# A change to a kernel

A Trainium2 kernel in raw Bass. Each change is traced through the code before it is run; then its result is given, and at the end why.

## The inputs

From the reference program:

~~~python
kernel_name = 'mk_flamingo_gated_d2_seqx_r4_9062c3'
~~~

The reference program's inputs, by name, type and shape:

~~~text
x: float32 [4, 512, 512]
ctx_1024: float32 [4, 512, 256]
g_xattn: float32 [2]
g_ffn: float32 [2]
L0_xattn_in_proj_w: float32 [512, 256]
L0_xattn_conv_w: float32 [512, 4]
L0_xattn_conv_b: float32 [512]
L0_xattn_x_proj_w: float32 [48, 512]
L0_xattn_dt_proj_w: float32 [512, 16]
L0_xattn_dt_proj_b: float32 [512]
L0_xattn_A_log: float32 [512, 16]
L0_xattn_D: float32 [512]
L0_ffn_gate_w: float32 [8, 512]
L0_ffn_w1: float32 [8, 512, 2048]
L0_ffn_b1: float32 [8, 2048]
L0_ffn_w2: float32 [8, 2048, 512]
L0_ffn_b2: float32 [8, 512]
L1_xattn_in_proj_w: float32 [512, 256]
L1_xattn_conv_w: float32 [512, 1, 4]
L1_xattn_conv_b: float32 [512]
L1_xattn_x_proj_w: float32 [48, 512]
L1_xattn_dt_proj_w: float32 [512, 16]
L1_xattn_dt_proj_b: float32 [512]
L1_xattn_A_log: float32 [512, 16]
L1_xattn_D: float32 [512]
L1_ffn_W1: float32 [2048, 512]
L1_ffn_W2: float32 [512, 2048]
L1_ffn_W3: float32 [2048, 512]
~~~

## The kernel

This version passes the check below. Parts that the changes do not touch are left out, as marked.

~~~python
from contextlib import ExitStack
import numpy as np
import concourse.bass as bass
from concourse import mybir
P = 128
NB, L, DM = 4, 512, 512
DC, DI, DS, DR, TAPS = 256, 512, 16, 16, 4
E, F = 8, 2048
ET = DI // P
TT = L // P
TILES = NB * TT
NC = 4
CH = DS // NC
KC = DC // P
KD = DM // P
FG = 512
FT = FG // P
NG = F // FG
HB = NB // 2
HTOK = HB * L
HTILES = HTOK // P
P_W, P_CB, P_DB, P_D, P_AL = 0, TAPS, TAPS + 1, TAPS + 2, TAPS + 3
NPAR = TAPS + 3 + DS
EPS = 1e-5
S_X, S_W, S_H = 256.0, 256.0, 64.0
N_SCALE = float(S_W / np.sqrt(F))
# ... lines 27 to 29 left out
ALU = mybir.AluOpType
ACT = mybir.ActivationFunctionType
AX = mybir.AxisListType
class Chain:
    def __init__(self, eng, sem):
        self.eng, self.sem, self.base, self.n, self.outer = eng, sem, 0, 0, []
    def step(self, ins):
        ins.then_inc(self.sem, 1)
        self.n += 1
    def join(self):
        self.eng.wait_ge(self.sem, self.base + self.n)
    def link(self, ins):
        self.step(ins)
        self.join()
    def enter(self, i, per):
        self.outer.append((self.base, self.n))
        self.base, self.n = self.base + self.n + i * per, 0
    def leave(self, per, count):
        assert self.n == per, f"the body marks {self.n}, not {per}"
        self.base, self.n = self.outer.pop()
        self.n += per * count
def build(nc, d):
    ctx = ExitStack()
    sb = lambda name, shape, dt=F32: ctx.enter_context(nc.sbuf_tensor(name, shape, dt))
    sem = lambda name: ctx.enter_context(nc.semaphore(name))
    bank = [ctx.enter_context(nc.psum_tensor(f"bank{i}", [P, 512], F32)) for i in range(8)]
# ... lines 56 to 63 left out
    par = [sb(f"par{l}", [P, ET, NPAR]) for l in range(2)]
# ... lines 65 to 84 left out
    onec = sb("onec", [P, 1])
# ... lines 86 to 93 left out
    l4, q4 = dA[:, 0], dA[:, 1]
    hd = pool[:, 10432:10432 + P]
    bcf = bc[:, :, :, :].rearrange("p a n t -> p (a n t)")
    wv = v(bcf, 0, 16 * DM, "p (h d) -> p h d", h=16)
    wz = v(bcf, 16 * DM, 16 * DM, "p (h d) -> p h d", h=16)
    zg = v(pt[:, :, :, :].rearrange("p s a t -> p (s a t)"), 0, TT * L, "p (t d) -> p t d", t=TT)
    stx = v(pool, 11264, 2 * CH * L, "p (s n t) -> p s n t", s=2, n=CH)
    stA = lambda c: st[:, c] if c < 2 else stx[:, c - 2]
    zt = v(pool, 1024, 2 * L, "p (s t) -> p s t", s=2)
    ctxb = v(pool, 0, KC * L, "p (k t) -> p k t", k=KC)
    u1 = v(pool, 5120, ET * L, "p (e t) -> p e t", e=ET)
    l1, q1, e1, r1 = (v(pool, o, 2 * L, "p (s t) -> p s t", s=2) for o in (2048, 3072, 7168, 8192))
    xTf = v(pool, 12288, 2 * KD * P, "p (s k t) -> p s k t", s=2, k=KD)
    logit = v(pool, 13312, TILES * E, "p (t e) -> p t e", t=TILES)
    lwork = v(pool, 13440, TILES * E, "p (t e) -> p t e", t=TILES)
    ones = pool[:, 13568:13568 + P]
    half = lambda o, n: pool[:, o:o + n // 2].bitcast(F16)
    xT = half(0, 2 * KD * HTOK).rearrange("p (a k t) -> p a k t", a=2, k=KD)
    w1g = half(4096, 2 * KD * FG).rearrange("p (a k f) -> p a k f", a=2, k=KD)
    w2g = half(6144, 2 * FT * DM).rearrange("p (a k f) -> p a k f", a=2, k=FT)
    hT = half(8192, 4 * FT * L).rearrange("p (a s f t) -> p a s f t", a=2, s=2, f=FT)
# ... lines 115 to 130 left out
    two = lambda name: [sem(f"{name}{l}") for l in range(2)]
    dma_w = two("dma_w")
    xin = two("xin")
    tap_last = two("tap_last")
    conv = two("conv")
    u_ready = two("u_ready")
    xdbl = two("xdbl")
    xd_ready = two("xd_ready")
    dtraw = two("dtraw")
    soft = two("soft")
    prep_ready = two("prep_ready")
    xd_out = two("xd_out")
    u_out = two("u_out")
    dd_out = two("dd_out")
    butterfly, had_mm, had_hi, had_lo = sem("butterfly"), sem("had_mm"), sem("had_hi"), sem("had_lo")
    had_out = two("had_out")
    slots = lambda name: [[sem(f"{name}{l}{s}") for s in range(2)] if l or name == "pt_in" else [] for l in range(2)]
    pt_in = slots("pt_in")
    bc_in = [sem(f"bc_in{c}") for c in range(NC)]
    dA_ready = slots("dA_ready")
    dA_free = slots("dA_free")
    bx_ready = slots("bx_ready")
    p_ready = slots("p_ready")
    st_free = slots("st_free")
    a_exp, a_bx, a_scan, a_p = sem("a_exp"), sem("a_bx"), sem("a_scan"), sem("a_p")
    a_summed = sem("a_summed")
# ... lines 157 to 160 left out
    y1_out = two("y1_out")
# ... lines 162 to 170 left out
    h_full, hid_hi, hid_lo = sem("h_full"), sem("hid_hi"), sem("hid_lo")
    up_done, down_done, evac_done = sem("up_done"), sem("down_done"), sem("evac_done")
    g_stats, g_std, g_norm, g_z = sem("g_stats"), sem("g_std"), sem("g_norm"), sem("g_z")
    y1_in, g_gated, g_turned, g_added = sem("y1_in"), sem("g_gated"), sem("g_turned"), sem("g_added")
    g_xturned, g_xhi, g_xT = sem("g_xturned"), sem("g_xhi"), sem("g_xT")
    cw_in, cw2_in = sem("cw_in"), sem("cw2_in")
    cw_hi, cw_lo = sem("cw_hi"), sem("cw_lo")
    c_up, c_sg, c_full, c_hi, c_lo, c_down, c_evac = (sem(x) for x in ("c_up", "c_sg", "c_full", "c_hi", "c_lo", "c_down", "c_evac"))
    out_sem = sem("out_sem")
    CR_BANK, CR_ONE, CR_TWO, CR_ST, CR_UP, CR_HID, CR_DOWN, CR_EV, CR_RING = ET, 1, 2, 3, 2 * FT, FT, 2 * TT, 3 * TT, NC
    opening = [(s, CR_BANK) for s in conv] + [(s, CR_RING) for s in (a_bx, a_p, a_summed)] + [(a_scan, CR_TWO), (soft[1], CR_TWO), (prep_ready[1], CR_TWO), (xin[1], CR_ONE),
               (y_gated, CR_TWO), (z_out, CR_ONE), (y_added, CR_TWO), (up_done, CR_UP), (h_full, CR_HID), (hid_lo, CR_TWO),
               (w1_lo, CR_ONE), (w2_lo, CR_ONE), (cw_lo, CR_ONE),
               (down_done, CR_DOWN), (evac_done, CR_EV), (b2_used, CR_ONE), (g_added, CR_BANK), (g_xT, CR_BANK),
               (c_up, CR_UP), (c_full, CR_TWO), (c_lo, CR_TWO), (c_down, CR_DOWN), (c_evac, CR_EV)]
    opening += [(s, CR_ONE) for g in (soft[:1], xd_out, u_out, dd_out, prep_ready[:1], y1_out, had_out) for s in g]
    opening += [(unit_done, CR_TWO)]
    opening += [(s, n) for g, n in ((dA_free, CR_ONE), (p_ready, CR_TWO), (st_free, CR_ST)) for l in g for s in l]
    block = ctx.enter_context(nc.Block())
    ENGINES = 5
    def end_phase(eng, k):
        eng.drain().then_inc(phase, 1)
        eng.wait_ge(phase, ENGINES * k)
    def hold(eng):
        eng.sem_inc(held, 1)
    flat = lambda ap: ap.rearrange("p n t -> p (n t)")
# ... lines 197 to 200 left out
    def _(sp):
# ... lines 202 to 204 left out
        def weights(l):
            sp.dma_start(inw, d[f"inw{l}"].rearrange("(k p) e -> p k e", p=P)).then_inc(dma_w[l], 16)
            sp.dma_start(xpw, d[f"xpw{l}"].rearrange("(k p) m -> p k m", p=P)).then_inc(dma_w[l], 16)
            sp.dma_start(dtw[32:48, :], d[f"dtw{l}"]).then_inc(dma_w[l], 16)
        weights(0)
        for l in range(2):
            sp.dma_start(par[l][:, :, :], d[f"par{l}"].rearrange("p (e n) -> p e n", e=ET)).then_inc(dma_par, 16)
        sp.dma_start(gates[:, :], d["gates"].to_broadcast([P, 4])).then_inc(dma_par, 16)
        sp.dma_start(iota[:, :], d["iota"].to_broadcast([P, E])).then_inc(dma_par, 16)
# ... lines 214 to 218 left out
        with sp.Fori(0, NB) as b:
            sp.wait_ge(z_ready, b + 1)
            sp.dma_start(d["z"][bass.ds(b, 1)].rearrange("o t p d -> p (o t) d"), zg).then_inc(z_out, 16)
            sp.wait_ge(xd_ready[0], b + 1)
            sp.dma_start(d["bc0"][bass.ds(b, 1)].rearrange("o n t -> (o n) t"), xd[0:32, :]).then_inc(xd_out[0], 16)
            sp.wait_ge(u_ready[0], ET * b + ET)
            sp.dma_start(d["prep0"][bass.ds(b, 1), 0].rearrange("o e p t -> p (o e) t"),
                         u4[:, bass.ds(b % 2, 1)].rearrange("p o e t -> p (o e) t")).then_inc(u_out[0], 16)
            sp.wait_ge(prep_ready[0], b + 1 + CR_ONE)
            sp.dma_start(d["prep0"][bass.ds(b, 1), 1].rearrange("o e p t -> p (o e) t"), l4).then_inc(dd_out[0], 16)
            sp.dma_start(d["prep0"][bass.ds(b, 1), 2].rearrange("o e p t -> p (o e) t"), q4).then_inc(dd_out[0], 16)
        sp.wait_ge(dtraw[0], ET * NB)
        weights(1)
        for h in range(4):
            sp.wait_ge(had_lo, 4 * h + 4)
            for a in range(2):
                sp.dma_start(d["w2h"][a, 4 * h * P:4 * h * P + 4 * P].rearrange("(h p) d -> p h d", p=P), w2s[:, h % 2, :, a]).then_inc(had_out[h % 2], 16)
        sp.wait_ge(xd_out[0], 16 * NB + CR_ONE)
        sp.wait_ge(u_out[0], 16 * NB + CR_ONE)
        sp.wait_ge(dd_out[0], 32 * NB + CR_ONE)
        sp.wait_ge(z_out, 16 * NB + CR_ONE)
        for s in range(2):
            sp.wait_ge(had_out[s], 32 * 2 + CR_ONE)
        sp.wait_ge(dma_x, 16)
        end_phase(sp, 1)
        def load(b, et):
            sp.wait_ge(y_gated, ET * b + et - 2 + 1 + CR_TWO)
            sp.dma_start(pt[:, et % 2], d["prep0"][bass.ds(b, 1), :, et].rearrange("o a p t -> p (o a) t")).then_inc(pt_in[0][et % 2], 16)
            sp.dma_start(zt[:, et % 2, :], d["z"][bass.ds(b, 1), et].rearrange("o p t -> p (o t)")).then_inc(pt_in[0][et % 2], 16)
        def spread(b, a, c, done):
            src = d["bc0"][bass.ds(b, 1), DS * a + CH * c:DS * a + CH * c + CH, :].rearrange("o n t -> o (n t)")
            sp.dma_start(flat(bc[:, a, CH * c:CH * c + CH, :]), src.to_broadcast([P, CH * L])).then_inc(done[c], 16)
        with sp.Fori(0, NB) as b:
            load(b, 0)
            sp.wait_ge(xin[1], ET * b + CR_ONE)
            sp.dma_start(ctxb, d["ctxT"].rearrange("(k p) t -> p k t", p=P)[:, :, bass.ds(b * L, L)]).then_inc(ctx_in, 16)
            for c in range(NC):
                n = NC * ET * (b - 1) + NC * (ET - 1) + c + 1
                sp.wait_ge(a_bx, n + CR_RING)
                spread(b, 0, c, a_b_in)
                sp.wait_ge(a_p, n + CR_RING)
                spread(b, 1, c, a_c_in)
            load(b, 1)
            load(b, 2)
            sp.wait_ge(u_ready[1], ET * b + ET)
            sp.dma_start(d["prep1"][bass.ds(b, 1), 0].rearrange("o e p t -> p (o e) t"), u1).then_inc(u_out[1], 16)
            sp.wait_ge(xd_ready[1], b + 1)
            sp.dma_start(d["bc1"][bass.ds(b, 1)].rearrange("o n t -> (o n) t"), xd[0:32, :]).then_inc(xd_out[1], 16)
            load(b, 3)
        sp.wait_ge(xd_out[1], 16 * NB + CR_ONE)
        sp.wait_ge(u_out[1], 16 * NB + CR_ONE)
        sp.wait_ge(dd_out[1], 64 * NB + CR_ONE)
        end_phase(sp, 2)
        def unit_load(b, et):
            sp.wait_ge(st_free[1][1], 8 * b + 2 * (et - 2) + 2 + CR_ST)
            sp.dma_start(pt[:, et % 2], d["prep1"][bass.ds(b, 1), :, et].rearrange("o a p t -> p (o a) t")).then_inc(pt_in[1][et % 2], 16)
        def bc_load(b, c):
            sp.wait_ge(p_ready[1][c % 2], 8 * (b - 1) + 2 * (ET - 1) + c // 2 + 1 + CR_TWO)
            for a in range(2):
                src = d["bc1"][bass.ds(b, 1), DS * a + CH * c:DS * a + CH * c + CH, :].rearrange("o n t -> o (n t)")
                sp.dma_start(flat(bc[:, a, CH * c:CH * c + CH, :]), src.to_broadcast([P, CH * L])).then_inc(bc_in[c], 16)
        for hf in range(2):
            sp.wait_ge(xT_ready, HTILES * hf + HTILES)
# ... lines 282 to 288 left out
        with sp.Fori(0, 2) as hf:
            sp.wait_ge(up_done, 64 * hf + CR_UP)
            for a in range(2):
                sp.dma_start(xT[:, a], d["xT"][bass.ds(hf, 1), a].rearrange("o (k p) t -> p (o k) t", p=P)).then_inc(xT_in, 16)
            with sp.Fori(0, 2) as i:
                e = sp.value_load(d["sel"][0:1, bass.ds(i, 1)], min_val=0, max_val=E - 1)
                j = 2 * hf + i
                sp.wait_ge(hid_lo, 32 * j + CR_TWO)
                sp.dma_start(b1s[:, :], d["b1"][bass.ds(e, 1)].rearrange("o p f -> p (o f)")).then_inc(b1_in, 16)
                sp.dma_start(b2b, d["b2"][bass.ds(e, 1)].to_broadcast([P, DM])).then_inc(b2_in, 16)
                for k in range(NG):
# ... lines 300 to 308 left out
                    if k == 0:
                        bc_load(j, 2)
                        bc_load(j, 3)
                    sp.wait_ge(st_free[1][1], 2 * w + CR_ST)
                    sp.dma_start(one(d["y1"][bass.ds(w, 1)].rearrange("o p t -> p o t")), yt[:, (k - 1) % 2, :]).then_inc(y1_out[(k - 1) % 2], 16)
        sp.wait_ge(st_free[1][1], 2 * NB * ET + CR_ST)
        sp.dma_start(d["y1"][NB * ET], yt[:, 1, :]).then_inc(y1_out[1], 16)
        sp.wait_ge(y1_out[0], 16 * 8 + CR_ONE)
        sp.wait_ge(y1_out[1], 16 * 9 + CR_ONE)
        end_phase(sp, 4)
        with sp.Fori(0, NB) as b:
            sp.wait_ge(g_added, ET * b + CR_BANK)
            sp.dma_start(y1b, d["y1"][bass.ds(ET * b + 1, ET)].rearrange("e p t -> p e t")).then_inc(y1_in, 16)
        end_phase(sp, 5)
        with sp.Fori(0, 2) as hf:
            for g in range(NG):
# ... lines 325 to 327 left out
                sp.dma_start(stage3, d["W3T"][:, g * FG:g * FG + FG].rearrange("(k p) f -> p k f", p=P)).then_inc(cw_in, 16)
                sp.wait_ge(c_down, 8 * w + CR_DOWN)
                for a in range(2):
                    sp.dma_start(w2g[:, a], d["w2h"][a, g * FG:g * FG + FG].rearrange("(k p) f -> p k f", p=P)).then_inc(cw2_in, 16)
# ... lines 332 to 335 left out
    def _(pe):
        mm = nc.tensor.matmul
        pe.wait_ge(dma_ctx, 16)
        def in_proj(b):
            for et in range(ET):
                pe.wait_ge(conv[0], ET * b + et + 1)
                for k in range(KC):
                    last = mm(bank[et][:, :], inw[:, k, et * P:et * P + P], ctxT[:, k, bass.ds(b * L, L)],
                              start=(k == 0), stop=(k == KC - 1))
                last.then_inc(xin[0], 1)
        def x_proj(b):
            pe.wait_ge(soft[0], b + CR_ONE)
            for k in range(ET):
                pe.wait_ge(u_ready[0], ET * b + k + 1)
                last = mm(bank[4][0:48, :], xpw[:, k, :], u_of(b, k), start=(k == 0), stop=(k == ET - 1))
            last.then_inc(xdbl[0], 1)
        def dt_proj(b):
            pe.wait_ge(xd_ready[0], b + 1)
            for et in range(ET):
                mm(bank[4 + et][:, :], dtw[32:48, et * P:et * P + P], xd[32:48, :], start=True, stop=True).then_inc(dtraw[0], 1)
# ... lines 356 to 364 left out
        pe.wait_ge(butterfly, 1)
        pe.wait_ge(conv[0], ET * NB + CR_BANK)
        for h in range(16):
            if h >= 4:
# ... lines 369 to 371 left out
        def turn(bk, src, done):
            for k in range(4):
                last = nc.tensor.transpose(bk[:, k * P:k * P + P], src[:, k * P:k * P + P], ident[:, :])
            last.then_inc(done, 1)
        def reduce_chunk(b, et, c):
            pe.wait_ge(a_p, NC * (ET * b + et) + c + 1 + CR_RING)
            for n in range(CH):
                last = mm(bank[et % 2][:, :], ident[:, :], stA(c)[:, n, :], start=(c == 0 and n == 0), stop=(c == NC - 1 and n == CH - 1))
            last.then_inc(a_summed, 1)
        def turn_unit(b, et):
            pe.wait_ge(y_gated, ET * b + et + 1 + CR_TWO)
            pe.wait_ge(y_added, ET * b + et - 2 + 1 + CR_TWO)
            turn(bank[2 + et % 2], yt[:, et % 2, :], y_turned)
        def in_proj1(b):
            pe.wait_ge(ctx_in, 16 * b + 16)
            for et in range(ET):
                pe.wait_ge(soft[1], 2 * (b - 1) + et // 2 + 1 + CR_TWO)
                for k in range(KC):
                    last = mm(bank[4 + et][:, :], inw[:, k, et * P:et * P + P], ctxb[:, k, :], start=(k == 0), stop=(k == KC - 1))
                last.then_inc(xin[1], 1)
        def x_proj1(b):
            pe.wait_ge(conv[1], ET * b + 1 + CR_BANK)
            for k in range(ET):
                pe.wait_ge(u_ready[1], ET * b + k + 1)
                last = mm(bank[4][0:48, :], xpw[:, k, :], u1[:, k, :], start=(k == 0), stop=(k == ET - 1))
            last.then_inc(xdbl[1], 1)
        def dt_proj1(b):
            pe.wait_ge(xd_ready[1], b + 1)
            for et in range(ET):
                mm(bank[4 + et][:, :], dtw[32:48, et * P:et * P + P], xd[32:48, :], start=True, stop=True).then_inc(dtraw[1], 1)
        def scan_sums(b, first):
            for et in range(ET):
                pe.wait_ge(unit_done, ET * b + et - 2 + 1 + CR_TWO)
                if et == 0:
                    in_proj1(b)
                reduce_chunk(b, et, 0)
                if et == 1:
                    x_proj1(b)
                reduce_chunk(b, et, 1)
                if et == 1:
                    dt_proj1(b)
                if et:
                    turn_unit(b, et - 1)
                elif not first:
                    turn_unit(b - 1, ET - 1)
                reduce_chunk(b, et, 2)
                reduce_chunk(b, et, 3)
        pe.wait_ge(dma_w[1], 48)
        scan_sums(0, True)
        with pe.Fori(0, NB - 1) as b:
            scan_sums(b + 1, False)
        turn_unit(NB - 1, ET - 1)
        end_phase(pe, 2)
        for t in range(TILES):
            pe.wait_ge(ln_done, 4 + t // TT + 1)
            if t >= 2:
# ... lines 428 to 437 left out
        def mm3(out, wt, tok, first, last_k):
            for m, (a, b) in enumerate(((0, 0), (0, 1), (1, 0))):
                ins = mm(out, wt[a], tok[b], start=(first and m == 0), stop=(last_k and m == 2))
            return ins
        with pe.Fori(0, 2) as hf:
            pe.wait_ge(xT_in, 32 * hf + 32)
            hold(pe)
            with pe.Fori(0, 2) as i:
                for k in range(NG):
                    w = 4 * (2 * hf + i) + k
                    pe.wait_ge(w1_lo, w + 1 + CR_ONE)
                    for g in range(2):
                        for f in range(FT):
                            pe.wait_ge(h_full, 8 * w + 4 * g + f - 4 + 1 + CR_HID)
                            for kd in range(KD):
                                last = mm3(bank[f][:, :], [w1g[:, a, kd, f * P:f * P + P] for a in range(2)],
# ... lines 454 to 456 left out
                    for g in range(2):
                        pe.wait_ge(hid_lo, 8 * w + 4 * g + FT + CR_TWO)
                        for t in range(TT):
                            pe.wait_ge(evac_done, 8 * w + 4 * g + t - 4 + 1 + CR_EV)
                            for f in range(FT):
                                last = mm3(bank[4 + t][:, :], [hT[:, a, g, f, t * P:t * P + P] for a in range(2)],
# ... lines 463 to 465 left out
        with pe.Fori(0, NB) as b:
            pe.wait_ge(g_gated, b + 1)
            for et in range(ET):
                pe.wait_ge(g_added, ET * b + et - 4 + 1 + CR_BANK)
                turn(bank[et], st[:, 1, et, :], g_turned)
            pe.wait_ge(g_norm, 2 * b + 2)
            for t in range(TT):
                pe.wait_ge(g_xT, TT * b + t - 4 + 1 + CR_BANK)
                turn(bank[4 + t], st[:, 0, t, :], g_xturned)
        end_phase(pe, 5)
        with pe.Fori(0, 2) as hf:
            for gi in range(NG):
                w = NG * hf + gi
                pe.wait_ge(cw_lo, w + 1 + CR_ONE)
                for g in range(2):
                    for f in range(FT):
                        pe.wait_ge(c_full, 8 * w + 4 * g + f - 2 + 1 + CR_TWO)
                        for m, wt in enumerate((w1g, w3g)):
                            for kd in range(KD):
# ... lines 485 to 489 left out
                for g in range(2):
                    pe.wait_ge(c_lo, 8 * w + 4 * g + FT + CR_TWO)
                    for t in range(TT):
                        pe.wait_ge(c_evac, 8 * w + 4 * g + t - 4 + 1 + CR_EV)
                        for f in range(FT):
                            last = mm3(bank[4 + t][:, :], [hT[:, a, g, f, t * P:t * P + P] for a in range(2)],
# ... lines 496 to 498 left out
    def _(act):
        A = nc.scalar.activation
        own = Chain(act, act_own)
# ... lines 502 to 507 left out
        def std(stats, done, n):
            act.wait_ge(stats, n)
            A(rstd[:, :], mv[:, :, 1], ACT.Sqrt, bias=epsc[:, 0:1]).then_inc(done, 1)
        def last_taps(b):
            for et in range(ET):
                act.wait_ge(xin[0], ET * b + et + 1)
                A(u_of(b, et), bank[et][:, :], ACT.Identity, bias=par[0][:, et, P_CB:P_CB + 1],
                  scale=par[0][:, et, P_W + TAPS - 1:P_W + TAPS]).then_inc(tap_last[0], 1)
        def silu_u(b):
            for et in range(ET):
                act.wait_ge(conv[0], ET * b + et + 1 + CR_BANK)
                hold(act)
                A(u_of(b, et), u_of(b, et), ACT.Silu).then_inc(u_ready[0], 1)
        def silu_z(b):
            act.wait_ge(ln_done, b + 1)
            A(flat(zg), flat(zg), ACT.Silu).then_inc(z_ready, 1)
        def copy_xd(b):
            act.wait_ge(xdbl[0], b + 1)
            act.wait_ge(xd_out[0], 16 * b + CR_ONE)
            A(xd[0:48, :], bank[4][0:48, :], ACT.Copy).then_inc(xd_ready[0], 1)
        def softplus(b):
            act.wait_ge(prep_ready[0], b + CR_ONE)
            for et in range(ET):
                act.wait_ge(dtraw[0], ET * b + et + 1)
                A(r4[:, et, :], bank[4 + et][:, :], ACT.Relu, bias=par[0][:, et, P_DB:P_DB + 1])
                ab = A(e4[:, et, :], bank[4 + et][:, :], ACT.Abs, bias=par[0][:, et, P_DB:P_DB + 1])
            own.link(ab)
            own.link(A(e4, e4, ACT.Exp, scale=-1.0))
            act.wait_ge(dd_out[0], 32 * b + CR_ONE)
            A(l4, e4, ACT.Ln, bias=onec[:, 0:1]).then_inc(soft[0], 1)
        last_taps(0)
        silu_u(0)
        with act.Fori(0, NB - 1) as b:
            own.enter(b, 2)
            copy_xd(b)
            std(ln_stats, ln_std, b + 1)
            act.wait_ge(u_out[0], 16 * b + CR_ONE)
            act.wait_ge(prep_ready[0], b + CR_ONE)
            last_taps(b + 1)
            softplus(b)
# ... lines 548 to 554 left out
        for h in range(16):
            act.wait_ge(had_mm, h + 1)
            if h >= 8 and h % 4 == 0:
                act.wait_ge(had_out[h // 4 % 2], 32 + CR_ONE)
            A(w2s[:, h // 4 % 2, h % 4, 0], bank[h % 4][:, :], ACT.Copy, scale=N_SCALE).then_inc(had_hi, 1)
        end_phase(act, 1)
        def exp_chunk(slot, delta, l, et, c):
            for n in range(CH):
                last = A(dA[:, slot, n, 1:], delta, ACT.Exp, scale=negA[l][:, et, CH * c + n:CH * c + n + 1])
            return last
        def exps0(b, et, c):
            if c == 0:
                act.wait_ge(pt_in[0][et % 2], 32 * (2 * b + et // 2) + 32)
            act.wait_ge(a_scan, NC * (ET * b + et) + c - 2 + 1 + CR_TWO)
            exp_chunk(c % 2, pt[:, et % 2, 1, 1:], 0, et, c).then_inc(a_exp, 1)
        def exps(b, et, c):
            s, m = c % 2, 8 * b + 2 * et + c // 2
            if c == 0:
                act.wait_ge(pt_in[1][et % 2], 16 * (2 * b + et // 2) + 16)
            act.wait_ge(dA_free[1][s], m + CR_ONE)
            exp_chunk(s, pt[:, et % 2, 1, 1:], 1, et, c).then_inc(dA_ready[1][s], 1)
        def last_taps1(b):
            act.wait_ge(u_out[1], 16 * b + CR_ONE)
            act.wait_ge(prep_ready[1], 2 * b + CR_TWO)
            for et in range(ET):
                act.wait_ge(xin[1], ET * b + et + 1 + CR_ONE)
                A(u1[:, et, :], bank[4 + et][:, :], ACT.Identity, bias=par[1][:, et, P_CB:P_CB + 1],
                  scale=par[1][:, et, P_W + TAPS - 1:P_W + TAPS]).then_inc(tap_last[1], 1)
        def silu1(b):
            for et in range(ET):
                act.wait_ge(conv[1], ET * b + et + 1 + CR_BANK)
                A(u1[:, et, :], u1[:, et, :], ACT.Silu).then_inc(u_ready[1], 1)
        def soft1(b, h):
            act.wait_ge(prep_ready[1], 2 * b + h + CR_TWO)
            act.wait_ge(dd_out[1], 64 * b + 32 * h + CR_ONE)
            for s in range(2):
                et = 2 * h + s
                act.wait_ge(dtraw[1], ET * b + et + 1)
                A(r1[:, s, :], bank[4 + et][:, :], ACT.Relu, bias=par[1][:, et, P_DB:P_DB + 1])
                ab = A(e1[:, s, :], bank[4 + et][:, :], ACT.Abs, bias=par[1][:, et, P_DB:P_DB + 1])
            own.link(ab)
            own.link(A(flat(e1), flat(e1), ACT.Exp, scale=-1.0))
            A(flat(l1), flat(e1), ACT.Ln, bias=onec[:, 0:1]).then_inc(soft[1], 1)
        def store1(b, h):
            act.wait_ge(prep_ready[1], 2 * b + h + 1 + CR_TWO)
            for a, part in enumerate((l1, q1)):
                act.dma_start(d["prep1"][bass.ds(b, 1), 1 + a, 2 * h:2 * h + 2].rearrange("o e p t -> p (o e) t"), part).then_inc(dd_out[1], 16)
        act.wait_ge(dA_zero, 1)
        with act.Fori(0, NB) as b:
            own.enter(b, 4)
            for et in range(ET):
                exps0(b, et, 0)
                if et == 3:
                    soft1(b, 1)
                exps0(b, et, 1)
                if et == 0:
                    last_taps1(b)
                if et == 1:
                    act.wait_ge(xdbl[1], b + 1)
                    act.wait_ge(xd_out[1], 16 * b + CR_ONE)
                    A(xd[0:48, :], bank[4][0:48, :], ACT.Copy).then_inc(xd_ready[1], 1)
                exps0(b, et, 2)
                if et == 2:
                    store1(b, 0)
                exps0(b, et, 3)
                if et == 0:
                    silu1(b)
                if et == 1:
                    soft1(b, 0)
                if et == 3:
                    store1(b, 1)
            own.leave(4, NB)
        end_phase(act, 2)
        for g in range(NB):
            std(ln_stats, ln_std, NB + g + 1)
            for t in range(TT * g, TT * g + TT):
                if t == HTILES:
                    act.wait_ge(xT_out, 32)
                act.wait_ge(xn_turned, t + 1)
                o = (t % HTILES) * P
# ... lines 635 to 639 left out
        act.wait_ge(rt_in, 1)
        A(lexp[:, :, :], lsel[:, :, :], ACT.Exp).then_inc(rt_exp, 1)
        end_phase(act, 3)
        def gelu(w, k, g, f):
            n = 8 * w + 4 * g + f
            act.wait_ge(up_done, n + 1 + CR_UP)
            act.wait_ge(hid_lo, n - 2 + 1 + CR_TWO)
            A(h32[:, f % 2], bank[f][:, :], ACT.Gelu_apprx_tanh, bias=b1s[:, k * FT + f:k * FT + f + 1], scale=1 / (S_X * S_W)).then_inc(h_full, 1)
            if f == 0:
                act.wait_ge(down_done, 8 * w + 4 * g + 4 - 8 + CR_DOWN)
            act.wait_ge(h_full, n + 1 + CR_HID)
            A(hT[:, 0, g, f, :], h32[:, f % 2], ACT.Copy, scale=S_H).then_inc(hid_hi, 1)
        def split_hi(arrived, n, dst, src, used, n_used, done):
            act.wait_ge(arrived, n)
            act.wait_ge(used, n_used)
            A(dst.rearrange("p k f -> p (k f)"), src.rearrange("p k f -> p (k f)"), ACT.Copy, scale=S_W).then_inc(done, 1)
        with act.Fori(0, 2) as hf:
            with act.Fori(0, 2) as i:
# ... lines 658 to 675 left out
        with act.Fori(0, NB) as b:
            std(g_stats, g_std, 2 * b + 1)
            act.wait_ge(g_norm, 2 * b + 1)
            A(flat(st[:, 1]), flat(st[:, 1]), ACT.Silu).then_inc(g_z, 1)
            std(g_stats, g_std, 2 * b + 2)
            for t in range(TT):
# ... lines 682 to 684 left out
        with act.Fori(0, 2) as hf:
            for gi in range(NG):
                w = NG * hf + gi
                act.wait_ge(cw_in, 32 * w + 32)
                act.wait_ge(c_up, 8 * w + CR_UP)
                A(w1g[:, 0].rearrange("p k f -> p (k f)"), stage.rearrange("p k f -> p (k f)"), ACT.Copy, scale=S_W)
                A(w3g[:, 0].rearrange("p k f -> p (k f)"), stage3.rearrange("p k f -> p (k f)"), ACT.Copy, scale=S_W).then_inc(cw_hi, 1)
                def hi(n, g, f):
                    act.wait_ge(c_full, n + 1 + CR_TWO)
                    A(hT[:, 0, g, f, :], h32[:, f % 2], ACT.Copy).then_inc(c_hi, 1)
                for g in range(2):
                    for f in range(FT):
                        n = 8 * w + 4 * g + f
                        act.wait_ge(c_up, n + 1 + CR_UP)
                        act.wait_ge(c_full, n - 2 + 1 + CR_TWO)
                        A(sg[:, f % 2, :], bank[f % 2][:, :], ACT.Silu, scale=1 / (S_X * S_W)).then_inc(c_sg, 1)
                        if f == 0:
                            act.wait_ge(c_down, 8 * w + 4 * g + 4 - 8 + CR_DOWN)
                        hi(n, g, f)
    @block.vector
    def _(dve):
        V = nc.vector
        own = Chain(dve, dve_own)
# ... lines 708 to 710 left out
        dve.wait_ge(dma_par, 16 * 6)
        def norm(tile_ap, dst, stats, std_done, done, n, scale=1.0):
            for t in range(TT):
                ins = V.bn_stats(bnst[:, t, :], tile_ap(t))
# ... lines 715 to 725 left out
            ins.then_inc(done, 1)
        def taps(u, l, first, done):
            for tap in range(1, TAPS):
                for et in range(ET):
                    if tap == 1:
                        dve.wait_ge(tap_last[l], first + et + 1)
                    o = u(et, tap)
                    ins = V.scalar_tensor_tensor(out=o, in0=bank[4 * l + et][:, 0:L - tap], scalar=par[l][:, et, P_W + TAPS - 1 - tap:P_W + TAPS - tap],
                                                 in1=o, op0=ALU.mult, op1=ALU.add)
                    if tap == TAPS - 1:
                        ins.then_inc(done, 1)
                if tap < TAPS - 1:
                    own.link(ins)
        def convolve(b):
            taps(lambda et, tap: u4[:, bass.ds(b % 2, 1), et, tap:].rearrange("p o t -> p (o t)"), 0, ET * b, conv[0])
        def delta(ef, rf, lf, qf, u, done):
            own.link(V.tensor_scalar(qf, ef, 1.0, 1.0, ALU.add, ALU.subtract))
            own.link(V.tensor_tensor(qf, ef, qf, ALU.subtract))
            own.link(V.tensor_tensor(lf, lf, qf, ALU.add))
            own.link(V.tensor_tensor(lf, lf, rf, ALU.add))
            V.tensor_tensor(qf, lf, u, ALU.mult).then_inc(done, 1)
        def delta0(b):
            dve.wait_ge(soft[0], b + 1 + CR_ONE)
            delta(flat(e4), flat(r4), flat(l4), flat(q4), u4[:, bass.ds(b % 2, 1)].rearrange("p o e t -> p (o e t)"), prep_ready[0])
        def delta1(b, h):
            dve.wait_ge(soft[1], 2 * b + h + 1 + CR_TWO)
            delta(*(flat(x) for x in (e1, r1, l1, q1)), flat(u1[:, 2 * h:2 * h + 2, :]), prep_ready[1])
        def norm_z(b):
            dve.wait_ge(z_out, 16 * b + CR_ONE)
            hold(dve)
            norm(lambda t: tile_of(TT * b + t), lambda t: zg[:, t, :], ln_stats, ln_std, ln_done, b + 1)
        convolve(0)
        dve.wait_ge(dma_x, 16)
        with dve.Fori(0, NB - 1) as b:
            own.enter(b, 8)
            norm_z(b)
# ... lines 762 to 766 left out
        for h in range(16):
            dve.wait_ge(had_hi, h + 1)
            V.scalar_tensor_tensor(out=w2s[:, h // 4 % 2, h % 4, 1], in0=bank[h % 4][:, :], scalar=N_SCALE, in1=w2s[:, h // 4 % 2, h % 4, 0],
                                   op0=ALU.mult, op1=ALU.subtract).then_inc(had_lo, 1)
        end_phase(dve, 1)
        def scan0(b, et, c):
            n = NC * (ET * b + et) + c
            dve.wait_ge(a_exp, n + 1)
            dve.wait_ge(a_bx, n + 1 + CR_RING)
            V.tensor_tensor_scan(flat(stA(c)), flat(dA[:, c % 2]), flat(stA(c)), 0.0, ALU.mult, ALU.add).then_inc(a_scan, 1)
            if et == 0:
                dve.wait_ge(a_c_in[c], 16 * b + 16)
            dve.wait_ge(a_scan, n + 1 + CR_TWO)
            V.tensor_tensor(stA(c), stA(c), bc[:, 1, CH * c:CH * c + CH, :], ALU.mult).then_inc(a_p, 1)
        def scan(b, et, c):
            s, m = c % 2, 8 * b + 2 * et + c // 2
            dve.wait_ge(dA_ready[1][s], m + 1)
            dve.wait_ge(bx_ready[1][s], m + 1)
            V.tensor_tensor_scan(flat(st[:, s]), flat(dA[:, s]), flat(st[:, s]), 0.0, ALU.mult, ALU.add).then_inc(dA_free[1][s], 1)
        def times_c(b, et, c):
            s, m = c % 2, 8 * b + 2 * et + c // 2
            dve.wait_ge(dA_free[1][s], m + 1 + CR_ONE)
            V.tensor_tensor(st[:, s], st[:, s], bc[:, 1, CH * c:CH * c + CH, :], ALU.mult).then_inc(p_ready[1][s], 1)
        dve.wait_ge(gates_ready, 1)
        def gate_unit(b, et):
            s, u = et % 2, ET * b + et
            dve.wait_ge(a_summed, NC * u + NC + CR_RING)
            V.scalar_tensor_tensor(out=yt[:, s, :], in0=pt[:, s, 0, :], scalar=par[0][:, et, P_D:P_D + 1], in1=bank[s][:, :],
                                   op0=ALU.mult, op1=ALU.add).then_inc(unit_done, 1)
            dve.wait_ge(unit_done, u + 1 + CR_TWO)
            V.tensor_tensor(yt[:, s, :], yt[:, s, :], zt[:, s, :], ALU.mult).then_inc(y_gated, 1)
        def add_unit(b, et):
            dve.wait_ge(y_turned, ET * b + et + 1)
            xs = x_sb[:, bass.ds(TT * b, TT), et * P:et * P + P]
            V.scalar_tensor_tensor(out=xs, in0=bank[2 + et % 2][:, :].rearrange("p (t e) -> p t e", t=TT), scalar=gates[:, 0:1],
                                   in1=xs, op0=ALU.mult, op1=ALU.add).then_inc(y_added, 1)
        def scan_batch(b, first):
            for et in range(ET):
                before = (b, et - 1) if et else (b - 1, ET - 1)
                scan0(b, et, 0)
                if et or not first:
                    gate_unit(*before)
                scan0(b, et, 1)
                if et or not first:
                    add_unit(*before)
                if et == 0:
                    taps(lambda et, tap: u1[:, et, tap:], 1, ET * b, conv[1])
                if et == 2:
                    delta1(b, 0)
                scan0(b, et, 2)
                if et == 3:
                    delta1(b, 1)
                scan0(b, et, 3)
        own.enter(0, 2 + 2 * 4)
        scan_batch(0, True)
        own.leave(2 + 2 * 4, 1)
        with dve.Fori(0, NB - 1) as b:
            own.enter(b, 2 + 2 * 4)
            scan_batch(b + 1, False)
            own.leave(2 + 2 * 4, NB - 1)
        gate_unit(NB - 1, ET - 1)
# ... lines 828 to 830 left out
        for g in range(NB):
# ... lines 832 to 834 left out
            for t in range(TT * g, TT * g + TT):
# ... lines 836 to 838 left out
                V.tensor_tensor(xT[:, 1, :, o:o + P], bank[4 + t % 2][:, :].rearrange("p (k t) -> p k t", k=KD), xT[:, 0, :, o:o + P],
                                ALU.subtract).then_inc(xT_ready, 1)
        dve.wait_ge(logit_mm, TILES)
        own.link(V.tensor_scalar(logit[:, :, :], bank[6][:, 0:TILES * E].rearrange("p (t e) -> p t e", e=E), 1 / S_X, None, ALU.mult))
        V.tensor_reduce(out=lsum[:, :], in_=logit[:, :, :].rearrange("p t e -> p e t"), axis=AX.X, op=ALU.add).then_inc(lsum_in, 1)
        dve.wait_ge(lsum_mm, 1)
        own.link(V.tensor_copy(lsum[:, :], bank[7][:, 0:E]))
# ... lines 846 to 870 left out
        def b_times(b, et, c):
            s, m = c % 2, 8 * b + 2 * et + c // 2
            if c == 0:
                dve.wait_ge(pt_in[1][et % 2], 16 * (2 * b + et // 2) + 16)
            if et == 0:
                dve.wait_ge(bc_in[c], 32 * b + 32)
            dve.wait_ge(st_free[1][s], m + CR_ST)
            V.tensor_tensor(st[:, s], pt[:, et % 2, 2:3, :].to_broadcast([P, CH, L]), bc[:, 0, CH * c:CH * c + CH, :],
                            ALU.mult).then_inc(bx_ready[1][s], 1)
# ... lines 880 to 882 left out
                def cf(t, src=coef):
                    return src[:, bass.ds(hf, 1), bass.ds(i, 1), t].rearrange("p a b -> p (a b)")
                def lo_hidden(w, g, f):
                    dve.wait_ge(hid_hi, 8 * w + 4 * g + f + 1)
                    V.scalar_tensor_tensor(out=hT[:, 1, g, f, :], in0=h32[:, f % 2], scalar=S_H, in1=hT[:, 0, g, f, :],
                                           op0=ALU.mult, op1=ALU.subtract).then_inc(hid_lo, 1)
                def lo_weights(hi, n, dst, done):
                    dve.wait_ge(hi, n)
                    f2 = lambda ap: ap.rearrange("p k f -> p (k f)")
                    V.scalar_tensor_tensor(out=f2(dst[:, 1]), in0=f2(stage), scalar=S_W, in1=f2(dst[:, 0]),
                                           op0=ALU.mult, op1=ALU.subtract).then_inc(done, 1)
                def evac(w, t):
                    dve.wait_ge(down_done, 8 * w + t + 1 + CR_DOWN)
                    dve.wait_ge(evac_done, 8 * w + t + 1 - 8 + CR_EV)
                    xt = tile_of(HTILES * hf + t)
                    V.scalar_tensor_tensor(out=xt, in0=bank[4 + t % 4][:, :], scalar=cf(t), in1=xt, op0=ALU.mult, op1=ALU.add).then_inc(evac_done, 1)
# ... lines 899 to 988 left out
    def _(gp):
        G = nc.gpsimd
        own = Chain(gp, pool_own)
# ... lines 992 to 1036 left out
def kernel(**a):
# ... lines 1038 to 1068 left out
    d = {k: nc.dram_tensor(f"in_{k}", v.shape, mybir.dt.from_np(v.dtype), kind="ExternalInput").ap() for k, v in host.items()}
    scratch = {"bc0": [NB, 2 * DS, L], "bc1": [NB, 2 * DS, L], "prep0": [NB, 3, ET, P, L], "prep1": [NB, 3, ET, P, L],
               "z": [NB, TT, P, L], "y1": [1 + NB * ET, P, L], "xT": [2, 2, DM, HTOK], "w2h": [2, F, DM]}
    for k, shape in scratch.items():
        d[k] = nc.dram_tensor(k, shape, F16 if k in ("xT", "w2h") else F32, kind="Internal").ap()
    d["sel"] = nc.dram_tensor("sel", [1, 8], U32, kind="Internal").ap()
    d["out"] = nc.dram_tensor("out_0", [NB * L, DM], F32, kind="ExternalOutput").ap()
# ... lines 1076 to 1079 left out
~~~

## The check

Each version is built for the chip and then run in the instruction-level simulator with its race detector on. The run must end, and the outputs must be finite and agree with the reference within bounds. A version can fail by a data race, a semaphore race, a deadlock, NaN or inf, wrong values, a read of memory that it has not written, or a refusal by the build. The simulator fills memory that was never written with NaN and refuses most reads of bytes that still belong to an earlier tile.

## Change 1, to the kernel above

~~~diff
--- before.py
+++ after.py
@@ -102,7 +102,8 @@
     zt = v(pool, 1024, 2 * L, "p (s t) -> p s t", s=2)
     ctxb = v(pool, 0, KC * L, "p (k t) -> p k t", k=KC)
     u1 = v(pool, 5120, ET * L, "p (e t) -> p e t", e=ET)
-    l1, q1, e1, r1 = (v(pool, o, 2 * L, "p (s t) -> p s t", s=2) for o in (2048, 3072, 7168, 8192))
+    l1, e1 = (v(pool, o, 4 * L, "p (h s t) -> p h s t", h=2, s=2) for o in (2048, 7168))
+    r1 = v(pool, 0, 2 * L, "p (s t) -> p s t", s=2)
     xTf = v(pool, 12288, 2 * KD * P, "p (s k t) -> p s k t", s=2, k=KD)
     logit = v(pool, 13312, TILES * E, "p (t e) -> p t e", t=TILES)
     lwork = v(pool, 13440, TILES * E, "p (t e) -> p t e", t=TILES)
@@ -177,13 +178,13 @@
     cw_hi, cw_lo = sem("cw_hi"), sem("cw_lo")
     c_up, c_sg, c_full, c_hi, c_lo, c_down, c_evac = (sem(x) for x in ("c_up", "c_sg", "c_full", "c_hi", "c_lo", "c_down", "c_evac"))
     out_sem = sem("out_sem")
-    CR_BANK, CR_ONE, CR_TWO, CR_ST, CR_UP, CR_HID, CR_DOWN, CR_EV, CR_RING = ET, 1, 2, 3, 2 * FT, FT, 2 * TT, 3 * TT, NC
-    opening = [(s, CR_BANK) for s in conv] + [(s, CR_RING) for s in (a_bx, a_p, a_summed)] + [(a_scan, CR_TWO), (soft[1], CR_TWO), (prep_ready[1], CR_TWO), (xin[1], CR_ONE),
+    CR_BANK, CR_ONE, CR_TWO, CR_ST, CR_UP, CR_HID, CR_DOWN, CR_EV, CR_RING, CR_DD = ET, 1, 2, 3, 2 * FT, FT, 2 * TT, 3 * TT, NC, 64
+    opening = [(s, CR_BANK) for s in conv] + [(s, CR_RING) for s in (a_bx, a_p, a_summed)] + [(a_scan, CR_TWO), (soft[1], CR_TWO), (prep_ready[1], CR_TWO), (dd_out[1], CR_DD),
                (y_gated, CR_TWO), (z_out, CR_ONE), (y_added, CR_TWO), (up_done, CR_UP), (h_full, CR_HID), (hid_lo, CR_TWO),
                (w1_lo, CR_ONE), (w2_lo, CR_ONE), (cw_lo, CR_ONE),
                (down_done, CR_DOWN), (evac_done, CR_EV), (b2_used, CR_ONE), (g_added, CR_BANK), (g_xT, CR_BANK),
                (c_up, CR_UP), (c_full, CR_TWO), (c_lo, CR_TWO), (c_down, CR_DOWN), (c_evac, CR_EV)]
-    opening += [(s, CR_ONE) for g in (soft[:1], xd_out, u_out, dd_out, prep_ready[:1], y1_out, had_out) for s in g]
+    opening += [(s, CR_ONE) for g in (soft[:1], xd_out, u_out, dd_out[:1], prep_ready[:1], y1_out, had_out) for s in g]
     opening += [(unit_done, CR_TWO)]
     opening += [(s, n) for g, n in ((dA_free, CR_ONE), (p_ready, CR_TWO), (st_free, CR_ST)) for l in g for s in l]
     block = ctx.enter_context(nc.Block())
@@ -250,7 +251,7 @@
             sp.dma_start(flat(bc[:, a, CH * c:CH * c + CH, :]), src.to_broadcast([P, CH * L])).then_inc(done[c], 16)
         with sp.Fori(0, NB) as b:
             load(b, 0)
-            sp.wait_ge(xin[1], ET * b + CR_ONE)
+            sp.wait_ge(prep_ready[1], 2 * b + CR_TWO)
             sp.dma_start(ctxb, d["ctxT"].rearrange("(k p) t -> p k t", p=P)[:, :, bass.ds(b * L, L)]).then_inc(ctx_in, 16)
             for c in range(NC):
                 n = NC * ET * (b - 1) + NC * (ET - 1) + c + 1
@@ -267,7 +268,7 @@
             load(b, 3)
         sp.wait_ge(xd_out[1], 16 * NB + CR_ONE)
         sp.wait_ge(u_out[1], 16 * NB + CR_ONE)
-        sp.wait_ge(dd_out[1], 64 * NB + CR_ONE)
+        sp.wait_ge(dd_out[1], 64 * NB + CR_DD)
         end_phase(sp, 2)
         def unit_load(b, et):
             sp.wait_ge(st_free[1][1], 8 * b + 2 * (et - 2) + 2 + CR_ST)
@@ -408,13 +409,13 @@
                 if et == 1:
                     x_proj1(b)
                 reduce_chunk(b, et, 1)
-                if et == 1:
-                    dt_proj1(b)
                 if et:
                     turn_unit(b, et - 1)
                 elif not first:
                     turn_unit(b - 1, ET - 1)
                 reduce_chunk(b, et, 2)
+                if et == 1:
+                    dt_proj1(b)
                 reduce_chunk(b, et, 3)
         pe.wait_ge(dma_w[1], 48)
         scan_sums(0, True)
@@ -577,7 +578,7 @@
             act.wait_ge(u_out[1], 16 * b + CR_ONE)
             act.wait_ge(prep_ready[1], 2 * b + CR_TWO)
             for et in range(ET):
-                act.wait_ge(xin[1], ET * b + et + 1 + CR_ONE)
+                act.wait_ge(xin[1], ET * b + et + 1)
                 A(u1[:, et, :], bank[4 + et][:, :], ACT.Identity, bias=par[1][:, et, P_CB:P_CB + 1],
                   scale=par[1][:, et, P_W + TAPS - 1:P_W + TAPS]).then_inc(tap_last[1], 1)
         def silu1(b):
@@ -586,26 +587,26 @@
                 A(u1[:, et, :], u1[:, et, :], ACT.Silu).then_inc(u_ready[1], 1)
         def soft1(b, h):
             act.wait_ge(prep_ready[1], 2 * b + h + CR_TWO)
-            act.wait_ge(dd_out[1], 64 * b + 32 * h + CR_ONE)
+            act.wait_ge(dd_out[1], 64 * (b - 1) + 32 * h + 32 + CR_DD)
             for s in range(2):
                 et = 2 * h + s
                 act.wait_ge(dtraw[1], ET * b + et + 1)
                 A(r1[:, s, :], bank[4 + et][:, :], ACT.Relu, bias=par[1][:, et, P_DB:P_DB + 1])
-                ab = A(e1[:, s, :], bank[4 + et][:, :], ACT.Abs, bias=par[1][:, et, P_DB:P_DB + 1])
+                ab = A(e1[:, h, s, :], bank[4 + et][:, :], ACT.Abs, bias=par[1][:, et, P_DB:P_DB + 1])
             own.link(ab)
-            own.link(A(flat(e1), flat(e1), ACT.Exp, scale=-1.0))
-            A(flat(l1), flat(e1), ACT.Ln, bias=onec[:, 0:1]).then_inc(soft[1], 1)
+            own.link(A(flat(e1[:, h]), flat(e1[:, h]), ACT.Exp, scale=-1.0))
+            A(flat(l1[:, h]), flat(e1[:, h]), ACT.Ln, bias=onec[:, 0:1]).then_inc(soft[1], 1)
         def store1(b, h):
             act.wait_ge(prep_ready[1], 2 * b + h + 1 + CR_TWO)
-            for a, part in enumerate((l1, q1)):
+            for a, part in enumerate((l1[:, h], e1[:, h])):
                 act.dma_start(d["prep1"][bass.ds(b, 1), 1 + a, 2 * h:2 * h + 2].rearrange("o e p t -> p (o e) t"), part).then_inc(dd_out[1], 16)
         act.wait_ge(dA_zero, 1)
         with act.Fori(0, NB) as b:
             own.enter(b, 4)
             for et in range(ET):
                 exps0(b, et, 0)
-                if et == 3:
-                    soft1(b, 1)
+                if et >= 2:
+                    soft1(b, et - 2)
                 exps0(b, et, 1)
                 if et == 0:
                     last_taps1(b)
@@ -614,15 +615,11 @@
                     act.wait_ge(xd_out[1], 16 * b + CR_ONE)
                     A(xd[0:48, :], bank[4][0:48, :], ACT.Copy).then_inc(xd_ready[1], 1)
                 exps0(b, et, 2)
-                if et == 2:
-                    store1(b, 0)
                 exps0(b, et, 3)
                 if et == 0:
                     silu1(b)
-                if et == 1:
-                    soft1(b, 0)
-                if et == 3:
-                    store1(b, 1)
+                if et >= 2:
+                    store1(b, et - 2)
             own.leave(4, NB)
         end_phase(act, 2)
         for g in range(NB):
@@ -739,9 +736,9 @@
         def convolve(b):
             taps(lambda et, tap: u4[:, bass.ds(b % 2, 1), et, tap:].rearrange("p o t -> p (o t)"), 0, ET * b, conv[0])
         def delta(ef, rf, lf, qf, u, done):
-            own.link(V.tensor_scalar(qf, ef, 1.0, 1.0, ALU.add, ALU.subtract))
-            own.link(V.tensor_tensor(qf, ef, qf, ALU.subtract))
-            own.link(V.tensor_tensor(lf, lf, qf, ALU.add))
+            own.link(V.tensor_tensor(lf, lf, rf, ALU.add))
+            own.link(V.tensor_scalar(rf, ef, 1.0, 1.0, ALU.add, ALU.subtract))
+            own.link(V.tensor_tensor(rf, ef, rf, ALU.subtract))
             own.link(V.tensor_tensor(lf, lf, rf, ALU.add))
             V.tensor_tensor(qf, lf, u, ALU.mult).then_inc(done, 1)
         def delta0(b):
@@ -749,7 +746,7 @@
             delta(flat(e4), flat(r4), flat(l4), flat(q4), u4[:, bass.ds(b % 2, 1)].rearrange("p o e t -> p (o e t)"), prep_ready[0])
         def delta1(b, h):
             dve.wait_ge(soft[1], 2 * b + h + 1 + CR_TWO)
-            delta(*(flat(x) for x in (e1, r1, l1, q1)), flat(u1[:, 2 * h:2 * h + 2, :]), prep_ready[1])
+            delta(*(flat(x) for x in (e1[:, h], r1, l1[:, h], e1[:, h])), flat(u1[:, 2 * h:2 * h + 2, :]), prep_ready[1])
         def norm_z(b):
             dve.wait_ge(z_out, 16 * b + CR_ONE)
             hold(dve)
@@ -804,18 +801,16 @@
             for et in range(ET):
                 before = (b, et - 1) if et else (b - 1, ET - 1)
                 scan0(b, et, 0)
+                scan0(b, et, 1)
                 if et or not first:
                     gate_unit(*before)
-                scan0(b, et, 1)
+                if et == 0:
+                    taps(lambda et, tap: u1[:, et, tap:], 1, ET * b, conv[1])
+                scan0(b, et, 2)
                 if et or not first:
                     add_unit(*before)
-                if et == 0:
-                    taps(lambda et, tap: u1[:, et, tap:], 1, ET * b, conv[1])
-                if et == 2:
-                    delta1(b, 0)
-                scan0(b, et, 2)
-                if et == 3:
-                    delta1(b, 1)
+                if et >= 2:
+                    delta1(b, et - 2)
                 scan0(b, et, 3)
         own.enter(0, 2 + 2 * 4)
         scan_batch(0, True)
~~~

### Trace

1. The diff, hunk by hunk.
   - `l1` and `e1` become two-half tensors at pool 2048..4096 and 7168..9216, `r1` moves to 0..1024, and `q1` goes.
   - `CR_DD` = 64 opens `dd_out[1]`. The opening of `xin[1]` goes.
   - SP: the `ctxb` load waits on `prep_ready[1]`, and the end wait uses `CR_DD`.
   - PE: `dt_proj1` moves behind chunk 2.
   - ACT: the `xin[1]` wait loses its credit. `soft1` indexes half h and has a new `dd_out[1]` wait. `store1` stores `l1[:, h]` and `e1[:, h]`. Both are called at et 2 and 3.
   - DVE: `delta` uses `rf` as scratch. `delta1` gives `e1[:, h]` as both ef and qf. `gate_unit`, `add_unit`, `taps` and `delta1` move.

2. Layout. `l1` and `e1` each hold 4 * 512 = 2048 words and cover exactly the old l1+q1 and e1+r1. `zt` is 1024..2048 and `u1` is 5120..7168, so neither is touched. The one new overlap is `r1` on `ctxb` (0..1024).

3. Can ACT write `r1` while PE reads `ctxb`? `soft1(b,0)` follows `last_taps1(b)`, which waited `xin[1]` >= 4b+4, and that is all of `in_proj1(b)`. Can SP reload `ctxb` while DVE reads `r1`? SP waits `prep_ready[1]` >= 2b+2. With two opening credits and two deltas a batch, that value means both deltas of b-1 have finished. At b=0 it is 2, the opening alone. The dropped `xin[1]` wait is implied: xin, then tap_last, conv, u_ready, x_proj and dt_proj, soft and prep_ready. Between halves, `soft1(b,1)` waits 2b+3, hence delta (b,0). The overlap is covered.

4. `xin[1]` count. With no opening, batch b leaves 4b+4, and `last_taps1` waits 4b+et+1. The two agree.

5. `delta` arithmetic. l+r comes first, then r = (e+1)-1, r = e-r, l += r, and q = l*u. These are the same terms in another order. Each step but the last is linked, so writing `e1[:, h]` last, after both of its reads, is ordered. There are still four links, so two deltas and two tap links make the 2+8 that `own.leave` asserts. In layer 0, `r4` is refilled only after the `prep_ready[0]` wait in `softplus`.

6. Can the moved calls lock up? At et=1 PE does chunks 0 and 1, `turn_unit(b,0)`, chunk 2 and then `dt_proj1`.
   - `turn_unit` needs `y_gated` for unit 0. DVE gives it after scan0(1,1), whose exponentials ACT issues before its xd copy.
   - ACT's xd copy needs `xdbl`, which PE issues after chunk 0. `soft1(b,0)` at et=2 needs `dtraw`, which PE issues at et=1 after chunk 2. Chunk 2 needs scan0(1,2), and ACT has already issued its exponentials.
   - `load(b,2)` needs `y_gated` of unit 0, given within et=1, before exps0(2,0).
   - The last trip is alike: delta (b,1) follows scan0(3,2), and SP's next `ctxb` load waits for it only afterwards.
   No cycle appears in the printed code. The Pool engine's part is left out and is not guessed at.

7. PSUM. `gate_unit` reads bank (et-1)%2 while PE fills bank et%2, and PE's next use of that bank waits `unit_done`. `dt_proj1` writes banks 4..7 behind `xd_ready`, thus after the xd copy read bank 4 and after all conv taps. No conflict is found.

8. Now the `dd_out[1]` wait, `64 * (b - 1) + 32 * h + 32 + CR_DD`, which equals 64b + 32h + 32. The semaphore opens at 64 and each `store1` adds 32 from two DMAs.
   - b=0, h=0: waits 32, met by the opening.
   - ACT issues store (0,0) at the end of et=2. Total issued is 96.
   - b=0, h=1: waits 64, met by the opening alone. Half 1 has no earlier store, so nothing is needed.
   - ACT issues store (0,1). Total issued is 128.
   - b=1, h=0: waits 96, with 128 issued.
   The question is whether 96 means store (0,0) has landed.

9. Does anything make (0,0) finish before (0,1) is issued? `store1(0,1)` waits only `prep_ready[1]` >= 4. `soft1(0,1)` waited 64, which the opening had already met. SP waits this semaphore only at the end of the phase. So nothing orders them: four DMAs with 64 increments are outstanding on one semaphore, and the wait needs any 32 of them. The Trainium skill's DMA page says a DMA's 16 increments come from engines that finish independently, that completion is not FIFO for an issuing engine, and that a wait can pass early when a later DMA's engine completions fill the count. It asks for one semaphore per in-flight slot. Here a lagging engine of (0,0) can be covered by fast engines of (0,1).

10. Middle trips are the same. At b=1, h=1 the wait is 128 while 160 are issued, so stores (0,1) and (1,0) can both supply it. At b=3, h=0 the wait is 224 with 256 issued. The old form waited 64b+32h+1 with one credit, which was exactly everything issued so far. The new wait always leaves one store group of slack. What it guards is `e1[:, h]`, written by Abs, and `l1[:, h]`, written by Ln, against the earlier store's read of the same half. No other wait on ACT, DVE or SP before that write covers the store's completion. The final SP wait, 64*4+64 = 320, is the full total and is sound.

11. Does elapsed time help? A whole unit's scans separate the store of (0,1) from `soft1(1,0)`, so the values would most likely be right and the bytes most likely read. That gives no ordering: the wait at 96 can still be met by different increments on paper, which a race detector looks for regardless of time. The rest of this code splits its slot-reused DMA counts (`pt_in`, `had_out`, `y1_out`, `a_b_in`) into one semaphore per slot, while this one count serves two halves.

12. Weighing. Layout, `ctxb` reuse, arithmetic, counts and engine order close. The fault left is the partial wait on `dd_out[1]`, present on every schedule from b=1. Its plain form is a wait that increments of different DMAs can meet. The unguarded overwrite of `l1`/`e1` is its consequence, a data race ranked second. The forecast is a semaphore race, first at `soft1(1,0)`.

Verdict before the run: it fails with a semaphore race (chance of passing: 10 in 100).

### Result

The version failed with a semaphore race.

~~~text
SemaphoreRace: Activation (I-4315) waits for semaphore $136 dd_out1 >= 96, which can be met by Activation (I-4359) (incremented it to 80), Activation (I-4364) (incremented it to 96) and also by Activation (I-4421) (incremented it to 112), Activation (I-4426) (incremented it to 128): on hardware the wait may pass after either.
~~~

## Trying a fix

Step 9 found it: I-4359 and I-4364 are the two DMAs of `store1(0, 0)`, I-4421 and I-4426 those of `store1(0, 1)`, and either pair can supply `dd_out1 >= 96` in `soft1(1, 0)`. Each half needs its own semaphore, waited on for everything issued so far.

~~~diff
--- before.py
+++ after.py
@@ -143,5 +143,5 @@
     xd_out = two("xd_out")
     u_out = two("u_out")
-    dd_out = two("dd_out")
+    dd_out = two("dd_out") + [sem("dd_out2")]
     butterfly, had_mm, had_hi, had_lo = sem("butterfly"), sem("had_mm"), sem("had_hi"), sem("had_lo")
     had_out = two("had_out")
@@ -179,11 +179,11 @@
     c_up, c_sg, c_full, c_hi, c_lo, c_down, c_evac = (sem(x) for x in ("c_up", "c_sg", "c_full", "c_hi", "c_lo", "c_down", "c_evac"))
     out_sem = sem("out_sem")
-    CR_BANK, CR_ONE, CR_TWO, CR_ST, CR_UP, CR_HID, CR_DOWN, CR_EV, CR_RING, CR_DD = ET, 1, 2, 3, 2 * FT, FT, 2 * TT, 3 * TT, NC, 64
-    opening = [(s, CR_BANK) for s in conv] + [(s, CR_RING) for s in (a_bx, a_p, a_summed)] + [(a_scan, CR_TWO), (soft[1], CR_TWO), (prep_ready[1], CR_TWO), (dd_out[1], CR_DD),
+    CR_BANK, CR_ONE, CR_TWO, CR_ST, CR_UP, CR_HID, CR_DOWN, CR_EV, CR_RING = ET, 1, 2, 3, 2 * FT, FT, 2 * TT, 3 * TT, NC
+    opening = [(s, CR_BANK) for s in conv] + [(s, CR_RING) for s in (a_bx, a_p, a_summed)] + [(a_scan, CR_TWO), (soft[1], CR_TWO), (prep_ready[1], CR_TWO),
                (y_gated, CR_TWO), (z_out, CR_ONE), (y_added, CR_TWO), (up_done, CR_UP), (h_full, CR_HID), (hid_lo, CR_TWO),
                (w1_lo, CR_ONE), (w2_lo, CR_ONE), (cw_lo, CR_ONE),
                (down_done, CR_DOWN), (evac_done, CR_EV), (b2_used, CR_ONE), (g_added, CR_BANK), (g_xT, CR_BANK),
                (c_up, CR_UP), (c_full, CR_TWO), (c_lo, CR_TWO), (c_down, CR_DOWN), (c_evac, CR_EV)]
-    opening += [(s, CR_ONE) for g in (soft[:1], xd_out, u_out, dd_out[:1], prep_ready[:1], y1_out, had_out) for s in g]
+    opening += [(s, CR_ONE) for g in (soft[:1], xd_out, u_out, dd_out, prep_ready[:1], y1_out, had_out) for s in g]
     opening += [(unit_done, CR_TWO)]
     opening += [(s, n) for g, n in ((dA_free, CR_ONE), (p_ready, CR_TWO), (st_free, CR_ST)) for l in g for s in l]
@@ -269,5 +269,6 @@
         sp.wait_ge(xd_out[1], 16 * NB + CR_ONE)
         sp.wait_ge(u_out[1], 16 * NB + CR_ONE)
-        sp.wait_ge(dd_out[1], 64 * NB + CR_DD)
+        for h in range(2):
+            sp.wait_ge(dd_out[1 + h], 32 * NB + CR_ONE)
         end_phase(sp, 2)
         def unit_load(b, et):
@@ -588,5 +589,5 @@
         def soft1(b, h):
             act.wait_ge(prep_ready[1], 2 * b + h + CR_TWO)
-            act.wait_ge(dd_out[1], 64 * (b - 1) + 32 * h + 32 + CR_DD)
+            act.wait_ge(dd_out[1 + h], 32 * b + CR_ONE)
             for s in range(2):
                 et = 2 * h + s
@@ -600,5 +601,5 @@
             act.wait_ge(prep_ready[1], 2 * b + h + 1 + CR_TWO)
             for a, part in enumerate((l1[:, h], e1[:, h])):
-                act.dma_start(d["prep1"][bass.ds(b, 1), 1 + a, 2 * h:2 * h + 2].rearrange("o e p t -> p (o e) t"), part).then_inc(dd_out[1], 16)
+                act.dma_start(d["prep1"][bass.ds(b, 1), 1 + a, 2 * h:2 * h + 2].rearrange("o e p t -> p (o e) t"), part).then_inc(dd_out[1 + h], 16)
         act.wait_ge(dA_zero, 1)
         with act.Fori(0, NB) as b:
~~~

Before `soft1(b, h)` exactly 32 * b increments of that half's stores and one opening credit exist, so its wait counts them all and no later store can stand in. The end of the phase waits for 129 on each semaphore. The engine order and the two-half layout stay as changed. One more semaphore is taken, and left-out lines, Pool's above all, could hide a second fault; both look unlikely to bite. Chance of passing: 86 in 100.

The patched version passed the check.

The pass confirms the split count, the counts of 129 and the larger set of semaphores in the simulator; the patched version was not run on a chip. It cures the fault and keeps the two halves. "Each half needs its own semaphore" is too strong: one count, waited on for everything issued, would also order the reuse, but would hold half 1 until `store1(b, 0)` lands. No hunk was tested alone.

## Why change 1 failed

The deciding rule is in the message and in the Trainium skill's DMA page: a wait for less than everything issued identifies no particular DMA when nothing orders their completion. Before the change, `64 * b + 32 * h + CR_ONE` asked for every increment issued so far plus the opening credit. On a chip, Abs and Ln could overwrite a half that its earlier store still reads; the intervening scans make that unlikely in time.

The trace in hindsight. The forecast was right, and steps 8 and 9 decided it.

Step 10's "always leaves one store group of slack" holds as a count of 32. At b=0, h=0 the wait is 32 against the opening's 64, so there the slack is opening credit and no store is in flight.

Step 11 is false in "The rest of this code splits its slot-reused DMA counts": `u_out[0]` alone serves both `b % 2` slots of `u4`. Its "A whole unit's scans" understates the distance: the units et=0 and et=1 and chunk 0 of et=2 lie between `store1(0, 1)` and `soft1(1, 0)`.

The patched version keeps the `r1` overlap and the moved `dt_proj1`, so its pass supports steps 3, 6 and 7 in the simulator. Step 6 left the unprinted Pool part open; the pass shows that it locks up nothing there.

To carry over. When a DMA wait is relaxed to leave a newer transfer in flight, as when a reused buffer becomes two halves, compare the wait with everything that may be issued on that semaphore before the wait passes. If it asks for less and nothing orders the transfers' completion, a shared count does not identify which one landed.
